# A change to a kernel

A Trainium2 kernel in Tile for eight cores. Each change is traced through the code before it is run; then its result is given, and at the end why.

## The inputs

From the reference program:

~~~python
kernel_name = 'mk_xattn_ffn_d1_seqx_r2_6991c6'
~~~

The reference program's inputs, by name, type and shape, before any split over the cores:

~~~text
x: bfloat16 [4, 1024, 512]
ctx_1024: bfloat16 [4, 1024, 512]
L0_xattn_Wq: bfloat16 [512, 512]
L0_xattn_bq: bfloat16 [512]
L0_xattn_Wk: bfloat16 [512, 512]
L0_xattn_bk: bfloat16 [512]
L0_xattn_Wv: bfloat16 [512, 512]
L0_xattn_bv: bfloat16 [512]
L0_xattn_Wo: bfloat16 [512, 512]
L0_xattn_bo: bfloat16 [512]
L0_ffn_clip_x: bfloat16 [1]
L0_ffn_clip_down: bfloat16 [1]
L0_ffn_w_gate: bfloat16 [1408, 512]
L0_ffn_w_up: bfloat16 [1408, 512]
L0_ffn_w_down: bfloat16 [512, 1408]
~~~

## The kernel

This version passes the check below.

~~~python
import ml_dtypes
import numpy as np
import concourse.bass as bass
import concourse.tile as tile
from concourse import mybir
from concourse.libnrt import (
    PhysicalAddress,
    get_dma_mask_from_physical,
    logical_to_physical_core_id,
)
F32 = mybir.dt.float32
BF16 = mybir.dt.bfloat16
I8 = mybir.dt.int8
ALU = mybir.AluOpType
ACTF = mybir.ActivationFunctionType
AX = mybir.AxisListType
I32 = mybir.dt.int32
BIG = 1.0e25
ENG = mybir.EngineType
D = 512
H = 16
DH = 32
SCALE = DH ** -0.5
NI = 11
NPBF = ml_dtypes.bfloat16
def input_shard_spec():
    b = ("core_a", "core_b")
    e = ("core_a", "core_b", "hbm")
    return {
        "x": (b, None, None),
        "ctx_1024": (b, None, None),
        "L0_ffn_w_down": (e, None),
    }
def kernel(tc, ins, outs):
    nc = tc.nc
    out = outs[0]
    x, ctx = ins["x"], ins["ctx_1024"]
    group = [list(range(8))]
    def core_target(arm, rank):
        base = arm.logical - arm.logical % 8
        phys = logical_to_physical_core_id(base + rank, arm.node_id_4, trn_type="TRN2")
        pa = PhysicalAddress.from_phys(phys, node_id=arm.node_id_4)
        mask = get_dma_mask_from_physical(int(arm) % 128, phys)
        return pa, mask
    pid = nc.partition_id()
    par = pid % 2
    from contextlib import ExitStack
    with ExitStack() as es:
        sb = es.enter_context(tc.sbuf_pool(name="sb", bufs=1))
        dr = None
        def T(shape, dt, name, **kw):
            return sb.tile(shape, dt, name=name, **kw)
        kT_own = T([128, 4, 512], BF16, "kT_own")
        kT_par = T([128, 4, 512], BF16, "kT_par")
        v_own = T([128, 4, H, DH + 1], BF16, "v_own")
        v_par = T([128, 4, H, DH + 1], BF16, "v_par")
        wgu_all = T([128, 8, 3, 4, 128], BF16, "wgu_all")
        wd_all = T([128, 8, NI, 64], BF16, "wd_all")
        mx1_all = T([1, 8, 1], F32, "mx1_all")
        mx2_all = T([1, 8, 1], F32, "mx2_all")
        outg = [T([128, 8, 512], BF16, f"outg{t}") for t in range(4)]
        chunks = [(0, 0, 256), (0, 256, 512), (1, 0, 512), (2, 0, 512), (3, 0, 512)]
        cc = es.enter_context(
            tc.collective(
                replica_groups=group,
                shared_outs=[kT_par[:], v_par[:], wgu_all[:], wd_all[:], mx1_all[:], mx2_all[:]]
                + [o[:] for o in outg],
                sems=7 + len(chunks),
            )
        )
        s_k0, s_k1, s_v, s_wgu, s_wd, s_m1, s_m2, *s_out = cc.sems
        c_in = T([128, 4, D], BF16, "c_in")
        x_in = T([128, 4, D], BF16, "x_in")
        cv = ctx[0].rearrange("(s p h) d -> h p s d", h=2, p=128)
        xv = x[0].rearrange("(s p h) d -> h p s d", h=2, p=128)
        wts = {}
        def load_w(n, eng):
            w = T([128, 4, D], BF16, n, tag=n)
            eng.dma_start(out=w[:], in_=ins["L0_xattn_" + n][:, :].rearrange("(k p) n -> p k n", p=128))
            wts[n] = w
        id_d = nc.inline_tensor(np.eye(128, dtype=np.float32).astype(NPBF), name="id_tab")
        warm = T([128, 512], BF16, "warm")
        nc.vector.memset(warm[:], 0.0)
        with tc.manual_schedule(engines={ENG.SP, ENG.Activation}):
            idf_d = nc.inline_tensor(np.eye(128, dtype=np.float32), name="idf_tab")
            ident = T([128, 128], BF16, "ident")
            for arm in tc.SwitchCoreId([ENG.SP, ENG.Activation], n=512):
                hh = arm.logical % 2
                for src, dst in ((xv, x_in), (cv, c_in)):
                    for q0, eng in ((0, nc.sync), (2, nc.scalar)):
                        eng.dma_start(out=dst[:, q0 : q0 + 2], in_=src[hh, :, q0 : q0 + 2])
                    if src is xv:
                        nc.sync.dma_start(out=ident[:], in_=id_d[:, :])
            load_w("Wk", nc.scalar)
            bqT = T([128, 4], BF16, "bqT")
            bkT = T([128, 4], BF16, "bkT")
            nc.sync.dma_start(out=bkT[:], in_=ins["L0_xattn_bk"][:].rearrange("(g p) -> p g", p=128))
            nc.sync.dma_start(out=bqT[:], in_=ins["L0_xattn_bq"][:].rearrange("(g p) -> p g", p=128))
            load_w("Wq", nc.sync)
            load_w("Wv", nc.sync)
            bv_b = T([128, D], BF16, "bv_b")
            bo_b = T([128, D], BF16, "bo_b")
            nc.sync.dma_start(out=bv_b[:], in_=ins["L0_xattn_bv"][:].unsqueeze(0).broadcast_to([128, D]))
            wg_in = T([128, 3, D], BF16, "wg_in")
            wd_in = T([64, 128 * NI], BF16, "wd_in")
            for arm in tc.SwitchCoreId([ENG.SP], n=512):
                rk = arm.logical % 8
                r6 = rk % 6
                for m, n, r0 in ((0, "L0_ffn_w_gate", 128 * rk), (1, "L0_ffn_w_up", 128 * rk),
                                 (2, "L0_ffn_w_gate" if r6 < 3 else "L0_ffn_w_up", 1024 + 128 * (r6 % 3))):
                    nc.sync.dma_start(out=wg_in[:, m], in_=ins[n][r0 : r0 + 128, :])
            nc.sync.dma_start(out=wd_in[:], in_=ins["L0_ffn_w_down"][:, :])
            load_w("Wo", nc.sync)
            nc.sync.dma_start(out=bo_b[:], in_=ins["L0_xattn_bo"][:].unsqueeze(0).broadcast_to([128, D]))
            clipv = T([128, 2], BF16, "clipv")
            nc.sync.dma_start(out=clipv[:, 0:1], in_=ins["L0_ffn_clip_x"][:].unsqueeze(0).broadcast_to([128, 1]))
            nc.sync.dma_start(out=clipv[:, 1:2], in_=ins["L0_ffn_clip_down"][:].unsqueeze(0).broadcast_to([128, 1]))
            mk = np.zeros((2, 128, 2, 128), np.float32)
            for hh in range(2):
                for ti, kh in enumerate((hh, 1 - hh)):
                    kk = kh + 2 * np.arange(128)[:, None]
                    qq = hh + 2 * np.arange(128)[None, :]
                    mk[hh, :, ti, :] = (qq >= kk)
            mk_d = nc.inline_tensor(mk.reshape(2, 128, 256).astype(NPBF), name="mk_tab")
            mask = T([128, 2, 128], BF16, "mask")
            nc.sync.dma_start(
                out=mask[:].rearrange("p t q -> p (t q)"),
                in_=mk_d[:, :, :][bass.ds(par, 1)].rearrange("o p q -> (o p) q"),
            )
            identf = T([128, 128], F32, "identf")
            nc.sync.dma_start(out=identf[:], in_=idf_d[:, :])
        ones1 = T([1, 128], F32, "ones1")
        nc.vector.memset(ones1[:], 1.0)
        ones1b = T([1, 128], BF16, "ones1b")
        nc.vector.memset(ones1b[:], 1.0)
        onesp = T([128, 1], F32, "onesp")
        nc.vector.memset(onesp[:], 1.0)
        mhalf = T([128, 4], F32, "mhalf")
        nc.vector.memset(mhalf[:], -0.5)
        psA = ExitStack()
        psS = psA.enter_context(tc.psum_pool(name="psS", bufs=2))
        psN = psA.enter_context(tc.psum_pool(name="psN", bufs=2))
        psP = psA.enter_context(tc.psum_pool(name="psP", bufs=2))
        qp = es.enter_context(tc.sbuf_pool(name="qp", bufs=2))
        frA = ExitStack()
        pb = frA.enter_context(tc.sbuf_pool(name="pb", bufs=8))
        def pp(shape, dt):
            return psP.tile(shape, dt, name="pp", tag="pp")
        nacc = [0]
        def pa(shape, dt):
            nacc[0] += 1
            return pp(shape, dt) if nacc[0] % 2 else psN.tile(shape, dt, name="acc", tag="acc")
        def transp(src_blocks, dst, evac, alloc=None):
            pt = (alloc or pp)([128, 4, 128], BF16)
            for k, s in enumerate(src_blocks):
                nc.tensor.transpose(pt[:, k, :], s, ident[:])
            evac(dst, pt[:])
        def ev_dve(dst, src):
            nc.vector.tensor_copy(out=dst, in_=src)
        def ev_act(dst, src):
            nc.scalar.copy(out=dst, in_=src)
        def partner_send(dst, src, sem):
            for arm in tc.SwitchCoreId([ENG.Pool], n=512):
                r = arm.logical % 8
                pa, msk = core_target(arm, r ^ 1)
                cc.remote_dma(dst, src, remote_sem=sem, pid=pa.pnc, routing_id=pa.rid, dma_engine_mask=msk)
        def ln_rs(mv, rs, t0, nt, pfx):
            ve = T([128, 4], F32, pfx + f"_ve{t0}")
            nc.vector.tensor_scalar(out=ve[:, t0 : t0 + nt], in0=mv[:, t0 : t0 + nt, 1], scalar1=1e-5, scalar2=None, op0=ALU.add)
            nc.gpsimd.tensor_tensor(out=rs[:, t0 : t0 + nt], in0=ve[:, t0 : t0 + nt], in1=mhalf[:, t0 : t0 + nt], op=ALU.pow)
        cT = T([128, 4, 512], BF16, "cT")
        mv1 = T([128, 4, 2], F32, "mv1")
        rs1 = T([128, 4], F32, "rs1")
        st1 = T([128, 4, 6], F32, "st1")
        xn = T([128, 4, D], BF16, "xn")
        xnT = T([128, 4, 512], BF16, "xnT")
        qbd = T([128, 4, H, 128], BF16, "qbd")
        xres = T([128, 4, D], F32, "xres")
        bkf = T([128, 4], F32, "bkf")
        sig = T([128, 2], F32, "sig")
        kTs = (kT_own, kT_par)
        vs = (v_own, v_par)
        rd_all = T([128, 4, H], F32, "rd_all")
        x1 = xres
        st2 = T([128, 4, 6], F32, "st2")
        mv2 = T([128, 4, 2], F32, "mv2")
        rs2 = T([128, 4], F32, "rs2")
        xn2 = T([128, 4, D], BF16, "xn2", tag="Wv")
        xnT2 = T([128, 4, 512], BF16, "xnT2", tag="Wk")
        pm1 = T([128, 5], F32, "pm1")
        def k_proj(m):
            pk = pp([128, 512], F32) if m >= 2 else psS.tile([128, 512], F32, name="sc", tag="sc")
            for k in range(4):
                nc.tensor.matmul(pk[:], lhsT=wts["Wk"][:, k, 128 * m : 128 * m + 128], rhs=cT[:, k, :],
                                 start=(k == 0), stop=(k == 3))
            nc.scalar.activation(out=kT_own[:, m, :], in_=pk[:], func=ACTF.Identity, bias=bkf[:, m : m + 1])
        def k_send(m, sem):
            partner_send(kT_par[:, m : m + 2], kT_own[:, m : m + 2], sem)
            cc.wait_inc(sem, 16, acquire=[kT_par[:, m : m + 2]])
        def q_proj(m):
            pq = pp([128, 512], F32)
            for k in range(4):
                nc.tensor.matmul(pq[:], lhsT=wts["Wq"][:, k, 128 * m : 128 * m + 128], rhs=xnT[:, k, :],
                                 start=(k == 0), stop=(k == 3))
            qT = qp.tile([128, 4, 128], BF16, name="qT", tag="qT")
            nc.vector.tensor_scalar(out=qT[:], in0=pq[:].rearrange("p (t q) -> p t q", q=128), scalar1=bqT[:, m : m + 1],
                                    scalar2=None, op0=ALU.add)
            for j in range(4):
                r = slice(32 * j, 32 * j + 32)
                nc.vector.tensor_copy(out=qbd[r, :, 4 * m + j, :], in_=qT[r])
        def v_proj(t):
            pv_ = pp([128, 512], F32)
            for k in range(4):
                nc.tensor.matmul(pv_[:], lhsT=cT[:, k, 128 * t : 128 * t + 128], rhs=wts["Wv"][:, k, :],
                                 start=(k == 0), stop=(k == 3))
            nc.vector.tensor_tensor(out=v_own[:, t, :, 0:DH], in0=pv_[:].rearrange("p (h d) -> p h d", d=DH),
                                    in1=bv_b[:].rearrange("p (h d) -> p h d", d=DH), op=ALU.add)
        def v_send():
            partner_send(v_par[:], v_own[:], s_v)
            cc.wait_inc(s_v, 16, acquire=[v_par[:]])
        units = []
        for hf in range(2):
            units += [(s, g, s) for s in range(3) for g in (2 * hf, 2 * hf + 1)]
            units += [(3, g, s) for g in (2 * hf, 2 * hf + 1) for s in (3, 0, 1, 2)]
        NU = len(units)
        Ps, accs, a_t = {}, {}, {}
        def scores(i):
            qt, g, seg = units[i]
            sc = psS.tile([128, 2, 4, 128], F32, name="sc", tag="sc")
            for ti in range(2):
                nc.tensor.matmul(sc[:, ti], lhsT=kTs[ti][:, g, 128 * seg : 128 * seg + 128], rhs=qbd[:, qt, 4 * g : 4 * g + 4, :],
                                 start=True, stop=True)
            P = pb.tile([128, 2, 4, 128], BF16, name="P", tag="P")
            nc.scalar.activation(out=P[:], in_=sc[:], func=ACTF.Exp, scale=SCALE)
            if qt == 3 and seg == 3:
                nc.gpsimd.tensor_tensor(out=P[:], in0=P[:], in1=mask[:].unsqueeze(2).broadcast_to([128, 2, 4, 128]), op=ALU.mult)
            Ps[i] = P
        def pv(i):
            P = Ps.pop(i)
            qt, g, seg = units[i]
            first_seg = seg == (3 if qt == 3 else qt)
            last_seg = seg == (2 if qt == 3 else qt)
            hf = g // 2
            if g % 2 == 0 and first_seg:
                accs[0] = psN.tile([128, 8, DH + 1], F32, name="acc", tag="acc")
            acc = accs[0]
            for j in range(4):
                for ti in range(2):
                    nc.tensor.matmul(acc[:, 4 * (g % 2) + j, :], lhsT=P[:, ti, j, :], rhs=vs[ti][:, seg, 4 * g + j, :],
                                     start=(g % 2 == 0 and first_seg and j == 0 and ti == 0), stop=(last_seg and ti == 1),
                                     skip_group_check=True)
            if last_seg and g % 2 == 1:
                if hf == 0:
                    a_t[qt] = pb.tile([128, 512], BF16, name="a_t", tag="a_t", bufs=4)
                rd = rd_all[:, qt, 8 * hf : 8 * hf + 8]
                nc.vector.reciprocal(out=rd, in_=acc[:, :, DH])
                nc.vector.tensor_tensor(out=a_t[qt][:, 256 * hf : 256 * hf + 256].rearrange("p (h d) -> p h d", d=DH),
                                        in0=acc[:, :, 0:DH], in1=rd.unsqueeze(2).broadcast_to([128, 8, DH]), op=ALU.mult)
        aTs, po_ = {}, {}
        def o_a(t, k0=0, k1=4, on_act=False):
            if k0 == 0:
                aTs[t] = pb.tile([128, 4, 128], BF16, name="aT", tag="aT", bufs=3)
            pt = pp([128, 4, 128], BF16)
            for k in range(k0, k1):
                nc.tensor.transpose(pt[:, k, :], a_t[t][:, 128 * k : 128 * k + 128], ident[:])
            (ev_act if on_act else ev_dve)(aTs[t][:, k0:k1], pt[:, k0:k1])
        def o_mm(t, g0, g1, first):
            for g in range(g0, g1):
                nc.tensor.matmul(po_[t][:], lhsT=aTs[t][:, g, :], rhs=wts["Wo"][:, g, :], start=(first and g == 0), stop=(g == 3))
        def o_stats(t, src):
            nc.vector.bn_stats(out=st2[:, t, :], in_=src)
            nc.vector.bn_aggr(out=mv2[:, t, :], in_=st2[:, t, :])
            ln_rs(mv2, rs2, t, 1, "ln2")
        def o_b(t):
            po_[t] = pp([128, 512], F32)
            o_mm(t, 0, 4, True)
            nc.vector.tensor_tensor(out=x1[:, t, :], in0=po_[t][:], in1=xres[:, t, :], op=ALU.add)
            o_stats(t, x1[:, t, :])
        def o_c(t):
            nc.vector.tensor_scalar(out=xn2[:, t, :], in0=x1[:, t, :], scalar1=mv2[:, t, 0:1], scalar2=rs2[:, t : t + 1],
                                    op0=ALU.subtract, op1=ALU.mult)
            nc.vector.tensor_reduce(out=pm1[:, t : t + 1], in_=xn2[:, t, :], axis=AX.X, op=ALU.max, apply_absolute_value=True)
        def o_d(t):
            transp([xn2[:, t, 128 * k : 128 * k + 128] for k in range(4)], xnT2[:, :, 128 * t : 128 * t + 128], ev_dve)
        mxw = T([128, 3], F32, "mxw")
        scw = T([128, 3], F32, "scw")
        inw = T([128, 3], F32, "inw")
        w8 = T([128, 3, D], I8, "w8")
        wq = T([128, 3, D], BF16, "wq")
        own_gu = T([128, 3, 4, 128], BF16, "wgu_own")
        mxd = T([64, 1], F32, "mxd")
        scd = T([64, 1], F32, "scd")
        ind = T([64, 1], F32, "ind")
        wd8 = T([64, 128 * NI], I8, "wd8")
        wdq = T([64, 128 * NI], BF16, "wdq")
        own_d = T([128, NI, 64], BF16, "wd_own")
        def gu_max(m):
            nc.vector.tensor_reduce(out=mxw[:, m : m + 1], in_=wg_in[:, m], axis=AX.X, op=ALU.max, apply_absolute_value=True)
        def gu_scale():
            nc.vector.tensor_scalar(out=scw[:], in0=mxw[:], scalar1=1.0 / 127.0, scalar2=None, op0=ALU.mult)
            nc.vector.reciprocal(out=inw[:], in_=scw[:])
        def gu_quant(m):
            nc.vector.tensor_scalar(out=w8[:, m], in0=wg_in[:, m], scalar1=inw[:, m : m + 1], scalar2=None, op0=ALU.mult)
            nc.vector.tensor_scalar(out=wq[:, m], in0=w8[:, m], scalar1=scw[:, m : m + 1], scalar2=None, op0=ALU.mult)
        def gu_tr(m):
            transp([wq[:, m, 128 * k : 128 * k + 128] for k in range(4)], own_gu[:, m], ev_dve)
        def gu_send():
            inc = cc.remote_dma_broadcast_einops(
                wgu_all[:].rearrange("p r m k c -> p r (m k c)"), own_gu[:].rearrange("p m k c -> p (m k c)"),
                remote_sem=s_wgu, repeat="R p c -> S p R c")
            cc.wait_inc(s_wgu, inc, acquire=[wgu_all[:]])
        def d_quant():
            nc.vector.tensor_reduce(out=mxd[:], in_=wd_in[:], axis=AX.X, op=ALU.max, apply_absolute_value=True)
            nc.vector.tensor_scalar(out=scd[:], in0=mxd[:], scalar1=1.0 / 127.0, scalar2=None, op0=ALU.mult)
            nc.vector.reciprocal(out=ind[:], in_=scd[:])
            nc.vector.tensor_scalar(out=wd8[:], in0=wd_in[:], scalar1=ind[:], scalar2=None, op0=ALU.mult)
            nc.vector.tensor_scalar(out=wdq[:], in0=wd8[:], scalar1=scd[:], scalar2=None, op0=ALU.mult)
        def d_tr():
            for t0, n in ((0, 8), (8, 3)):
                pt = pp([128, 8, 64], BF16)
                for i in range(n):
                    t = t0 + i
                    nc.tensor.transpose(pt[:, i, :], wdq[:, 128 * t : 128 * t + 128], ident[0:64, 0:64])
                nc.vector.tensor_copy(out=own_d[:, t0 : t0 + n, :], in_=pt[:, 0:n, :])
        def d_send():
            inc = cc.remote_dma_broadcast_einops(
                wd_all[:].rearrange("p r t c -> p r (t c)"), own_d[:].rearrange("p t c -> p (t c)"),
                remote_sem=s_wd, repeat="R p c -> S p R c")
            cc.wait_inc(s_wd, inc, acquire=[wd_all[:]])
        def clip_scales():
            nc.scalar.activation(out=sig[:], in_=clipv[:], func=ACTF.Exp, scale=-1.0)
            nc.vector.tensor_scalar(out=sig[:], in0=sig[:], scalar1=1.0, scalar2=None, op0=ALU.add)
            nc.vector.reciprocal(out=sig[:], in_=sig[:])
            nc.vector.tensor_scalar(out=sig[:], in0=sig[:], scalar1=1.0 / 127.0, scalar2=None, op0=ALU.mult)
        def warm_pe(n):
            pw = pp([128, 512], F32)
            for _ in range(n):
                nc.tensor.matmul(pw[:], lhsT=warm[:, 0:128], rhs=warm[:], start=True, stop=True)
        gmin = T([128, 1], F32, "gmin")
        gsum = T([128, 1], F32, "gsum")
        gok = T([128, 1], F32, "gok")
        unsafe = T([1, 1], I32, "unsafe")
        def guard_flags():
            flat = rd_all[:].rearrange("p t h -> p (t h)")
            nc.vector.tensor_reduce(out=gmin[:], in_=flat, axis=AX.X, op=ALU.min)
            nc.vector.tensor_reduce(out=gsum[:], in_=flat, axis=AX.X, op=ALU.add)
            nc.vector.tensor_scalar(out=gok[:], in0=gmin[:], scalar1=1.0 / BIG, scalar2=None, op0=ALU.is_gt)
            nc.vector.scalar_tensor_tensor(out=gok[:], in0=gsum[:], scalar=BIG, in1=gok[:], op0=ALU.is_lt, op1=ALU.mult)
        def guard_count():
            pc = pp([1, 1], F32)
            nc.tensor.matmul(pc[:], lhsT=onesp[:], rhs=gok[:], start=True, stop=True)
            nc.vector.tensor_scalar(out=unsafe[:], in0=pc[:], scalar1=127.5, scalar2=None, op0=ALU.is_lt)
        def redo_attention():
            mT = pb.tile([128, 2, 128], F32, name="mT", tag="mT", bufs=1)
            pt = pp([128, 2, 128], BF16)
            for ti in range(2):
                nc.tensor.transpose(pt[:, ti, :], mask[:, ti, :], ident[:])
            nc.vector.tensor_scalar(out=mT[:], in0=pt[:], scalar1=1.0, scalar2=1.0e30, op0=ALU.subtract, op1=ALU.mult)
            a_f = pb.tile([128, 4, 512], BF16, name="a_f", tag="a_f", bufs=1)
            with tc.For_i(0, H, 1) as h:
                for qt in range(4):
                    segs = (0, 1, 2, 3) if qt == 3 else (qt,)
                    n = len(segs)
                    ps = psS.tile([128, 4, 2, 128], F32, name="sc", tag="sc")
                    for si, seg in enumerate(segs):
                        for ti in range(2):
                            nc.tensor.matmul(
                                ps[:, si, ti, :],
                                lhsT=qbd[:, qt, bass.ds(h, 1), :].rearrange("p o q -> p (o q)"),
                                rhs=kTs[ti][:, bass.ds(h // 4, 1), 128 * seg : 128 * seg + 128].rearrange("p o q -> p (o q)"),
                                start=True, stop=True)
                    if qt == 3:
                        nc.vector.tensor_tensor(out=ps[:, 3], in0=ps[:, 3], in1=mT[:], op=ALU.add)
                    sm = pb.tile([128, 4], F32, name="sm", tag="sm", bufs=2)
                    nc.vector.tensor_reduce(out=sm[:, 0:1], in_=ps[:, 0:n], axis=AX.XYZ, op=ALU.max)
                    nc.vector.tensor_scalar(out=sm[:, 1:2], in0=sm[:, 0:1], scalar1=-SCALE, scalar2=None, op0=ALU.mult)
                    Pq = pb.tile([128, 4, 2, 128], BF16, name="P", tag="P")
                    nc.scalar.activation(out=Pq[:, 0:n], in_=ps[:, 0:n], func=ACTF.Exp, bias=sm[:, 1:2], scale=SCALE,
                                         accum_out=sm[:, 2:3])
                    nc.vector.reciprocal(out=sm[:, 3:4], in_=sm[:, 2:3])
                    pT = pp([128, 4, 2, 128], BF16)
                    for si in range(n):
                        for ti in range(2):
                            nc.tensor.transpose(pT[:, si, ti, :], Pq[:, si, ti, :], ident[:])
                    PT = pb.tile([128, 4, 2, 128], BF16, name="P", tag="P")
                    nc.vector.tensor_copy(out=PT[:, 0:n], in_=pT[:, 0:n])
                    acc = psN.tile([128, DH], F32, name="acc", tag="acc")
                    for si, seg in enumerate(segs):
                        for ti in range(2):
                            nc.tensor.matmul(acc[:], lhsT=PT[:, si, ti, :],
                                             rhs=vs[ti][:, seg, bass.ds(h, 1), 0:DH].rearrange("p o d -> p (o d)"),
                                             start=(si == 0 and ti == 0), stop=(si == n - 1 and ti == 1))
                    nc.vector.tensor_scalar(out=a_f[:, qt, bass.ds(h * DH, DH)], in0=acc[:], scalar1=sm[:, 3:4], scalar2=None,
                                            op0=ALU.mult)
            with tc.For_i(0, 4, 1) as qv:
                def at(ap):
                    return ap[:, bass.ds(qv, 1)].rearrange("p o d -> p (o d)")
                aT = pb.tile([128, 4, 128], BF16, name="aT", tag="aT", bufs=3)
                transp([a_f[:, bass.ds(qv, 1), 128 * k : 128 * k + 128].rearrange("p o d -> p (o d)") for k in range(4)],
                       aT[:], ev_act)
                po = pp([128, 512], F32)
                nc.tensor.matmul(po[:], lhsT=ident[:], rhs=at(x_in), start=True, stop=False)
                nc.tensor.matmul(po[:], lhsT=ones1b[:], rhs=bo_b[0:1, :], start=False, stop=False)
                for g in range(4):
                    nc.tensor.matmul(po[:], lhsT=aT[:, g, :], rhs=wts["Wo"][:, g, :], start=False, stop=(g == 3))
                nc.scalar.copy(out=at(x1), in_=po[:])
                st = pb.tile([128, 12], F32, name="st", tag="st", bufs=1)
                nc.vector.bn_stats(out=st[:, 0:6], in_=po[:])
                nc.vector.bn_aggr(out=st[:, 6:8], in_=st[:, 0:6])
                nc.vector.tensor_scalar(out=st[:, 8:9], in0=st[:, 7:8], scalar1=1e-5, scalar2=None, op0=ALU.add)
                nc.gpsimd.tensor_tensor(out=st[:, 9:10], in0=st[:, 8:9], in1=mhalf[:, 0:1], op=ALU.pow)
                nc.vector.tensor_scalar(out=at(xn2), in0=po[:], scalar1=st[:, 6:7], scalar2=st[:, 9:10],
                                        op0=ALU.subtract, op1=ALU.mult)
                nc.vector.tensor_reduce(out=pm1[:, bass.ds(qv, 1)], in_=at(xn2), axis=AX.X, op=ALU.max,
                                        apply_absolute_value=True)
                transp([xn2[:, bass.ds(qv, 1), 128 * k : 128 * k + 128].rearrange("p o d -> p (o d)") for k in range(4)],
                       xnT2[:, :, bass.ds(qv * 128, 128)], ev_act)
        with tc.manual_schedule(engines={ENG.PE, ENG.Activation, ENG.DVE, ENG.Pool}):
            warm_pe(14)
            nc.gpsimd.memset(qbd[:, :, 0:4, :], 0.0)
            nc.gpsimd.memset(qbd[:, :, 4:8, :], 0.0)
            nc.gpsimd.memset(v_own[:, :, :, DH : DH + 1], 1.0)
            for t0 in (0, 2):
                for t in range(t0, t0 + 2):
                    nc.vector.bn_stats(out=st1[:, t, :], in_=x_in[:, t, :])
                for t in range(t0, t0 + 2):
                    nc.vector.bn_aggr(out=mv1[:, t, :], in_=st1[:, t, :])
                ln_rs(mv1, rs1, t0, 2, "ln1")
            nc.gpsimd.tensor_copy(out=bkf[:], in_=bkT[:])
            def x_norm(t):
                nc.vector.tensor_scalar(out=xn[:, t, :], in0=x_in[:, t, :], scalar1=mv1[:, t, 0:1], scalar2=rs1[:, t : t + 1],
                                        op0=ALU.subtract, op1=ALU.mult)
            def x_tr(t, ev):
                transp([xn[:, t, 128 * k : 128 * k + 128] for k in range(4)], xnT[:, :, 128 * t : 128 * t + 128], ev, pa)
            x_norm(0)
            x_norm(1)
            for t in range(4):
                transp([c_in[:, t, 128 * k : 128 * k + 128] for k in range(4)], cT[:, :, 128 * t : 128 * t + 128],
                       ev_dve if t % 2 else ev_act, pa)
            x_norm(2)
            x_norm(3)
            x_tr(0, ev_act)
            x_tr(1, ev_dve)
            k_proj(0)
            x_tr(2, ev_act)
            x_tr(3, ev_dve)
            k_proj(1)
            k_send(0, s_k0)
            nc.gpsimd.memset(qbd[:, :, 8:12, :], 0.0)
            nc.gpsimd.memset(qbd[:, :, 12:16, :], 0.0)
            q_proj(0)
            q_proj(1)
            def x_res(t):
                nc.gpsimd.tensor_tensor(out=xres[:, t, :], in0=x_in[:, t, :], in1=bo_b[:], op=ALU.add)
            v_proj(0)
            after = {
                0: [lambda: v_proj(1)],
                1: [lambda: v_proj(2), lambda: gu_max(0)],
                2: [lambda: v_proj(3), v_send, lambda: gu_max(1), lambda: gu_max(2), gu_scale],
                3: [lambda: k_proj(2), lambda: gu_quant(0)],
                4: [lambda: k_proj(3), lambda: k_send(2, s_k1), lambda: gu_quant(1)],
                5: [lambda: q_proj(2), lambda: gu_quant(2)],
                6: [lambda: q_proj(3)],
                7: [lambda: gu_tr(0)],
                8: [lambda: gu_tr(1)],
                9: [lambda: gu_tr(2), gu_send, clip_scales],
                10: [lambda: x_res(0), lambda: x_res(1), lambda: x_res(2)],
                11: [d_quant],
                15: [d_tr, d_send],
            }
            after.update({
                19: [lambda: o_a(0, on_act=True)],
                21: [lambda: o_b(0), lambda: o_a(1, on_act=True)],
                23: [lambda: o_b(1), lambda: o_a(2, on_act=True), lambda: o_c(0)],
                25: [lambda: o_b(2), lambda: o_d(0), lambda: o_c(1)],
                26: [lambda: o_a(3, 0, 2)],
                27: [lambda: o_c(2)],
            })
            npv = 0
            for i in range(NU):
                scores(i)
                lag = 7 if i < 7 else max(3, 7 - (i - 6))
                while npv < i - lag + 1:
                    pv(npv)
                    npv += 1
                for f in after.get(i, []):
                    f()
            while npv < NU:
                pv(npv)
                npv += 1
            sg1 = T([1, 2, 128], F32, "sg1")
            for m in range(2):
                nc.vector.tensor_copy(out=sg1[:, m], in_=sig[0:1, m : m + 1].broadcast_to([1, 128]))
            po = po_[3] = pp([128, 512], F32)
            nc.tensor.matmul(po[:], lhsT=ident[:], rhs=x_in[:, 3, :], start=True, stop=False)
            nc.tensor.matmul(po[:], lhsT=ones1b[:], rhs=bo_b[0:1, :], start=False, stop=False)
            o_mm(3, 0, 2, False)
            o_a(3, 2, 4)
            guard_flags()
            loc3 = T([128, 1], F32, "loc3")
            nc.vector.tensor_reduce(out=loc3[:], in_=pm1[:, 0:3], axis=AX.X, op=ALU.max)
            o_mm(3, 2, 4, False)
            nc.scalar.copy(out=x1[:, 3, :], in_=po[:])
            o_stats(3, po[:])
            o_d(1)
            guard_count()
            o_d(2)
            dx = T([128, 512], F32, "dx", tag="cT")
            dmax = T([128, 1], F32, "dmax")
            loc = T([128, 1], F32, "m1_loc")
            nc.vector.tensor_scalar(out=dx[:], in0=x1[:, 3, :], scalar1=mv2[:, 3, 0:1], scalar2=None, op0=ALU.subtract)
            nc.vector.tensor_reduce(out=dmax[:], in_=dx[:], axis=AX.X, op=ALU.max, apply_absolute_value=True)
            nc.vector.tensor_scalar(out=loc[:], in0=dmax[:], scalar1=rs2[:, 3:4], scalar2=loc3[:], op0=ALU.mult, op1=ALU.max)
            snd1 = T([1, 1], F32, "snd1")
            def part_max(loc, snd, mk_ps):
                pt = mk_ps([1, 128], F32)
                nc.tensor.transpose(pt[:], loc[:], identf[:])
                nc.vector.tensor_reduce(out=snd[:], in_=pt[:], axis=AX.X, op=ALU.max)
            warm_pe(2)
            part_max(loc, snd1, pp)
            nc.vector.tensor_scalar(out=xn2[:, 3, :], in0=dx[:], scalar1=rs2[:, 3:4], scalar2=None, op0=ALU.mult)
            transp([xn2[:, 3, 128 * k : 128 * k + 128] for k in range(4)], xnT2[:, :, 384:512], ev_act)
            bad = nc.values_load(unsafe[0:1, 0:1], min_val=0, max_val=1)
            with tc.If(bad > 0):
                redo_attention()
                nc.vector.tensor_reduce(out=loc[:], in_=pm1[:, 0:4], axis=AX.X, op=ALU.max)
                part_max(loc, snd1, pp)
            def exchange(snd, allbuf, sem, pfx, mk_ps, sg1, fill):
                inc = cc.remote_dma_broadcast_einops(allbuf[:], snd[:], remote_sem=sem, repeat="R p c -> S p R c")
                cc.wait_inc(sem, inc, acquire=[allbuf[:]])
                fill()
                pb_ = mk_ps([128, 8], F32)
                nc.tensor.matmul(pb_[:], lhsT=sg1, rhs=allbuf[:].rearrange("p r c -> p (r c)"), start=True, stop=True)
                gm = T([128, 1], F32, pfx + "_gm")
                nc.vector.tensor_reduce(out=gm[:], in_=pb_[:], axis=AX.X, op=ALU.max)
                return gm
            scr = T([128, 1], F32, "scr")
            nc.scalar.activation(out=scr[:], in_=mhalf[:, 0:1], func=ACTF.Silu)
            s1 = exchange(snd1, mx1_all, s_m1, "m1", pp, sg1[:, 0], lambda: warm_pe(3))
            i1 = T([128, 1], F32, "i1")
            nc.vector.reciprocal(out=i1[:], in_=s1[:])
            xq8 = T([128, 4, 512], I8, "xq8")
            xqT = T([128, 4, 512], BF16, "xqT", tag="Wq")
            for k in (1, 3):
                nc.scalar.activation(out=xq8[:, k], in_=xnT2[:, k], func=ACTF.Copy, scale=i1[:])
            for k in (0, 1, 2, 3):
                if k % 2 == 0:
                    nc.vector.tensor_scalar(out=xq8[:, k], in0=xnT2[:, k], scalar1=i1[:], scalar2=None, op0=ALU.mult)
                nc.vector.tensor_copy(out=xqT[:, k], in_=xq8[:, k])
        psA.close()
        frA.close()
        psB = es.enter_context(tc.psum_pool(name="psB", bufs=1))
        gp = es.enter_context(tc.sbuf_pool(name="gp", bufs=3))
        hT = gp.tile([128, NI, 512], BF16, name="hT", bufs=1)
        pm2 = T([128, NI], F32, "pm2")
        nb = 0
        def bank(shape, name):
            nonlocal nb
            nb += 1
            return psB.tile(shape, F32, name=f"{name}{nb}", tag=f"b{(nb - 1) % 7}")
        def mxbank(shape, dt):
            return psB.tile(shape, dt, name="mx", tag="mx")
        def wtile(m, k, t):
            if t < 8:
                return wgu_all[:, t, m, k, :]
            return wgu_all[:, t - 8 + 3 * m, 2, k, :]
        def ffn_act(t, pg, pu):
            sg = gp.tile([128, 512], F32, name="sg", tag="sg")
            nc.scalar.activation(out=sg[:], in_=pg[:], func=ACTF.Silu, scale=s1[:])
            nc.vector.tensor_tensor(out=hT[:, t, :], in0=pu[:], in1=sg[:], op=ALU.mult)
            nc.vector.tensor_reduce(out=pm2[:, t : t + 1], in_=hT[:, t, :], axis=AX.X, op=ALU.max, apply_absolute_value=True)
        with tc.manual_schedule(engines={ENG.PE, ENG.Activation, ENG.DVE}):
            for ts in ((0, 1),) + tuple((t,) for t in range(2, NI)):
                banks = {(t, m): bank([128, 512], "pgu") for t in ts for m in range(2)}
                if len(ts) > 1:
                    order = [(k, t, m) for k in range(4) for t in ts for m in range(2)]
                else:
                    order = [(k, t, m) for t in ts for m in range(2) for k in range(4)]
                for k, t, m in order:
                    nc.tensor.matmul(banks[t, m][:], lhsT=wtile(m, k, t), rhs=xqT[:, k, :], start=(k == 0), stop=(k == 3))
                for t in ts:
                    ffn_act(t, banks[t, 0], banks[t, 1])
            def warm_b(n):
                pw = mxbank([128, 512], F32)
                for _ in range(n):
                    nc.tensor.matmul(pw[:], lhsT=warm[:, 0:128], rhs=warm[:], start=True, stop=True)
            loc2 = T([128, 1], F32, "loc2")
            snd2 = T([1, 1], F32, "snd2")
            nc.vector.tensor_reduce(out=loc2[:], in_=pm2[:], axis=AX.X, op=ALU.max)
            part_max(loc2, snd2, mxbank)
            u2 = exchange(snd2, mx2_all, s_m2, "m2", mxbank, sg1[:, 1], lambda: warm_b(5))
            warm_b(3)
            s2 = T([128, 1], F32, "s2")
            i2 = T([128, 1], F32, "i2")
            nc.vector.reciprocal(out=i2[:], in_=u2[:])
            nc.vector.tensor_tensor(out=s2[:], in0=u2[:], in1=s1[:], op=ALU.mult)
        ov = out[:, :, :].rearrange("b (s p h) d -> s p b h d", h=2, p=128)
        for ci, (q, n0, n1) in enumerate(chunks):
            qs = slice(128 * q, 128 * q + 128)
            if n0 == 0:
                h8 = gp.tile([128, NI, 128], I8, name="h8", tag="h8")
                for a, b, on_act in ((0, 6, False), (6, NI, True)) if q == 0 else ((0, NI, True),):
                    if on_act:
                        nc.scalar.activation(out=h8[:, a:b], in_=hT[:, a:b, qs], func=ACTF.Copy, scale=i2[:])
                    else:
                        nc.vector.tensor_scalar(out=h8[:, a:b], in0=hT[:, a:b, qs], scalar1=i2[:], scalar2=None, op0=ALU.mult)
                    nc.vector.tensor_copy(out=hT[:, a:b, qs], in_=h8[:, a:b])
                ot = gp.tile([128, 512], BF16, name="ot", tag="ot", bufs=4)
            pd = bank([128, 512], "pd")
            for t in range(NI):
                nc.tensor.matmul(pd[:, 0 : n1 - n0], lhsT=hT[:, t, qs], rhs=wd_all[:, n0 // 64 : n1 // 64, t, :],
                                 start=(t == 0), stop=(t == NI - 1))
            nc.vector.scalar_tensor_tensor(out=ot[:, n0:n1], in0=pd[:, 0 : n1 - n0], scalar=s2[:], in1=x1[:, q, n0:n1],
                                           op0=ALU.mult, op1=ALU.add)
            for arm in tc.SwitchCoreId([ENG.Pool, ENG.SP], n=512):
                r = arm.logical % 8
                if r == 0:
                    nc.sync.dma_start(out=ov[q][:, 0, 0, n0:n1], in_=ot[:, n0:n1])
                    cc.wait_inc(s_out[ci], 80, acquire=[outg[q][:, :, n0:n1]])
                    if n1 - n0 == 512:
                        nc.sync.dma_start(out=ov[q][:, 1:4].rearrange("p b h d -> p b (h d)"),
                                          in_=outg[q][:, 2:8].rearrange("p (b h) d -> p b (h d)", h=2))
                    else:
                        for b in range(1, 4):
                            nc.sync.dma_start(out=ov[q][:, b, :, n0:n1], in_=outg[q][:, 2 * b : 2 * b + 2, n0:n1])
                    nc.sync.dma_start(out=ov[q][:, 0, 1, n0:n1], in_=outg[q][:, 1, n0:n1])
                else:
                    pa, msk = core_target(arm, 0)
                    cc.remote_dma(outg[q][:, r, n0:n1], ot[:, n0:n1], remote_sem=s_out[ci], pid=pa.pnc, routing_id=pa.rid,
                                  dma_engine_mask=msk)
~~~

## The check

Each version is built for the chip and then run in the instruction-level simulator with its race detector on. The run must end, and the outputs must be finite and agree with the reference within bounds. A version can fail by a data race, a semaphore race, a deadlock, NaN or inf, wrong values, a read of memory that it has not written, or a refusal by the build. The simulator fills memory that was never written with NaN and refuses most reads of bytes that still belong to an earlier tile. Tile gives a tile its slot at its first write; tiles of one tag take their slots in the order in which the code first writes them, while other ready work may be reordered; a deadlock over slots is found when the kernel is built.

## Change 1, to the kernel above

~~~diff
--- before.py
+++ after.py
@@ -59,7 +59,7 @@
         mx1_all = T([1, 8, 1], F32, "mx1_all")
         mx2_all = T([1, 8, 1], F32, "mx2_all")
         outg = [T([128, 8, 512], BF16, f"outg{t}") for t in range(4)]
-        chunks = [(0, 0, 256), (0, 256, 512), (1, 0, 512), (2, 0, 512), (3, 0, 512)]
+        chunks = [(q, n0, n0 + 256) for q in range(4) for n0 in (0, 256)]
         cc = es.enter_context(
             tc.collective(
                 replica_groups=group,
@@ -259,7 +259,7 @@
         aTs, po_ = {}, {}
         def o_a(t, k0=0, k1=4, on_act=False):
             if k0 == 0:
-                aTs[t] = pb.tile([128, 4, 128], BF16, name="aT", tag="aT", bufs=3)
+                aTs[t] = pb.tile([128, 4, 128], BF16, name="aT", tag="aT", bufs=4)
             pt = pp([128, 4, 128], BF16)
             for k in range(k0, k1):
                 nc.tensor.transpose(pt[:, k, :], a_t[t][:, 128 * k : 128 * k + 128], ident[:])
@@ -277,11 +277,12 @@
             nc.vector.tensor_tensor(out=x1[:, t, :], in0=po_[t][:], in1=xres[:, t, :], op=ALU.add)
             o_stats(t, x1[:, t, :])
         def o_c(t):
-            nc.vector.tensor_scalar(out=xn2[:, t, :], in0=x1[:, t, :], scalar1=mv2[:, t, 0:1], scalar2=rs2[:, t : t + 1],
+            nc.gpsimd.tensor_scalar(out=xn2[:, t, :], in0=x1[:, t, :], scalar1=mv2[:, t, 0:1], scalar2=rs2[:, t : t + 1],
                                     op0=ALU.subtract, op1=ALU.mult)
+        def o_m(t):
             nc.vector.tensor_reduce(out=pm1[:, t : t + 1], in_=xn2[:, t, :], axis=AX.X, op=ALU.max, apply_absolute_value=True)
         def o_d(t):
-            transp([xn2[:, t, 128 * k : 128 * k + 128] for k in range(4)], xnT2[:, :, 128 * t : 128 * t + 128], ev_dve)
+            transp([xn2[:, t, 128 * k : 128 * k + 128] for k in range(4)], xnT2[:, :, 128 * t : 128 * t + 128], ev_act)
         mxw = T([128, 3], F32, "mxw")
         scw = T([128, 3], F32, "scw")
         inw = T([128, 3], F32, "inw")
@@ -327,11 +328,14 @@
                 wd_all[:].rearrange("p r t c -> p r (t c)"), own_d[:].rearrange("p t c -> p (t c)"),
                 remote_sem=s_wd, repeat="R p c -> S p R c")
             cc.wait_inc(s_wd, inc, acquire=[wd_all[:]])
+        sg1 = T([1, 2, 128], F32, "sg1")
         def clip_scales():
             nc.scalar.activation(out=sig[:], in_=clipv[:], func=ACTF.Exp, scale=-1.0)
             nc.vector.tensor_scalar(out=sig[:], in0=sig[:], scalar1=1.0, scalar2=None, op0=ALU.add)
             nc.vector.reciprocal(out=sig[:], in_=sig[:])
             nc.vector.tensor_scalar(out=sig[:], in0=sig[:], scalar1=1.0 / 127.0, scalar2=None, op0=ALU.mult)
+            for m in range(2):
+                nc.gpsimd.tensor_copy(out=sg1[:, m], in_=sig[0:1, m : m + 1].broadcast_to([1, 128]))
         def warm_pe(n):
             pw = pp([128, 512], F32)
             for _ in range(n):
@@ -395,7 +399,7 @@
             with tc.For_i(0, 4, 1) as qv:
                 def at(ap):
                     return ap[:, bass.ds(qv, 1)].rearrange("p o d -> p (o d)")
-                aT = pb.tile([128, 4, 128], BF16, name="aT", tag="aT", bufs=3)
+                aT = pb.tile([128, 4, 128], BF16, name="aT", tag="aT", bufs=4)
                 transp([a_f[:, bass.ds(qv, 1), 128 * k : 128 * k + 128].rearrange("p o d -> p (o d)") for k in range(4)],
                        aT[:], ev_act)
                 po = pp([128, 512], F32)
@@ -469,12 +473,12 @@
                 15: [d_tr, d_send],
             }
             after.update({
-                19: [lambda: o_a(0, on_act=True)],
-                21: [lambda: o_b(0), lambda: o_a(1, on_act=True)],
-                23: [lambda: o_b(1), lambda: o_a(2, on_act=True), lambda: o_c(0)],
-                25: [lambda: o_b(2), lambda: o_d(0), lambda: o_c(1)],
-                26: [lambda: o_a(3, 0, 2)],
-                27: [lambda: o_c(2)],
+                19: [lambda: o_a(0)],
+                20: [lambda: o_a(3, 0, 2)],
+                21: [lambda: o_b(0), lambda: o_a(1), lambda: o_c(0)],
+                23: [lambda: o_m(0), lambda: o_b(1), lambda: o_a(2), lambda: o_c(1)],
+                25: [lambda: o_m(1)],
+                27: [lambda: o_b(2), lambda: o_c(2)],
             })
             npv = 0
             for i in range(NU):
@@ -488,36 +492,34 @@
             while npv < NU:
                 pv(npv)
                 npv += 1
-            sg1 = T([1, 2, 128], F32, "sg1")
-            for m in range(2):
-                nc.vector.tensor_copy(out=sg1[:, m], in_=sig[0:1, m : m + 1].broadcast_to([1, 128]))
             po = po_[3] = pp([128, 512], F32)
             nc.tensor.matmul(po[:], lhsT=ident[:], rhs=x_in[:, 3, :], start=True, stop=False)
             nc.tensor.matmul(po[:], lhsT=ones1b[:], rhs=bo_b[0:1, :], start=False, stop=False)
             o_mm(3, 0, 2, False)
             o_a(3, 2, 4)
             guard_flags()
+            o_m(2)
+            o_mm(3, 2, 4, False)
+            for t in range(3):
+                o_d(t)
             loc3 = T([128, 1], F32, "loc3")
-            nc.vector.tensor_reduce(out=loc3[:], in_=pm1[:, 0:3], axis=AX.X, op=ALU.max)
-            o_mm(3, 2, 4, False)
-            nc.scalar.copy(out=x1[:, 3, :], in_=po[:])
             o_stats(3, po[:])
-            o_d(1)
-            guard_count()
-            o_d(2)
             dx = T([128, 512], F32, "dx", tag="cT")
             dmax = T([128, 1], F32, "dmax")
             loc = T([128, 1], F32, "m1_loc")
-            nc.vector.tensor_scalar(out=dx[:], in0=x1[:, 3, :], scalar1=mv2[:, 3, 0:1], scalar2=None, op0=ALU.subtract)
+            nc.vector.tensor_scalar(out=dx[:], in0=po[:], scalar1=mv2[:, 3, 0:1], scalar2=None, op0=ALU.subtract)
             nc.vector.tensor_reduce(out=dmax[:], in_=dx[:], axis=AX.X, op=ALU.max, apply_absolute_value=True)
+            nc.scalar.copy(out=x1[:, 3, :], in_=po[:])
+            nc.vector.tensor_reduce(out=loc3[:], in_=pm1[:, 0:3], axis=AX.X, op=ALU.max)
             nc.vector.tensor_scalar(out=loc[:], in0=dmax[:], scalar1=rs2[:, 3:4], scalar2=loc3[:], op0=ALU.mult, op1=ALU.max)
             snd1 = T([1, 1], F32, "snd1")
             def part_max(loc, snd, mk_ps):
                 pt = mk_ps([1, 128], F32)
                 nc.tensor.transpose(pt[:], loc[:], identf[:])
                 nc.vector.tensor_reduce(out=snd[:], in_=pt[:], axis=AX.X, op=ALU.max)
-            warm_pe(2)
+            warm_pe(5)
             part_max(loc, snd1, pp)
+            guard_count()
             nc.vector.tensor_scalar(out=xn2[:, 3, :], in0=dx[:], scalar1=rs2[:, 3:4], scalar2=None, op0=ALU.mult)
             transp([xn2[:, 3, 128 * k : 128 * k + 128] for k in range(4)], xnT2[:, :, 384:512], ev_act)
             bad = nc.values_load(unsafe[0:1, 0:1], min_val=0, max_val=1)
@@ -536,7 +538,8 @@
                 return gm
             scr = T([128, 1], F32, "scr")
             nc.scalar.activation(out=scr[:], in_=mhalf[:, 0:1], func=ACTF.Silu)
-            s1 = exchange(snd1, mx1_all, s_m1, "m1", pp, sg1[:, 0], lambda: warm_pe(3))
+            s1 = exchange(snd1, mx1_all, s_m1, "m1", pp, sg1[:, 0], lambda: warm_pe(8))
+            warm_pe(3)
             i1 = T([128, 1], F32, "i1")
             nc.vector.reciprocal(out=i1[:], in_=s1[:])
             xq8 = T([128, 4, 512], I8, "xq8")
@@ -552,7 +555,7 @@
         psB = es.enter_context(tc.psum_pool(name="psB", bufs=1))
         gp = es.enter_context(tc.sbuf_pool(name="gp", bufs=3))
         hT = gp.tile([128, NI, 512], BF16, name="hT", bufs=1)
-        pm2 = T([128, NI], F32, "pm2")
+        pm2 = T([128, NI + 1], F32, "pm2")
         nb = 0
         def bank(shape, name):
             nonlocal nb
@@ -564,11 +567,12 @@
             if t < 8:
                 return wgu_all[:, t, m, k, :]
             return wgu_all[:, t - 8 + 3 * m, 2, k, :]
-        def ffn_act(t, pg, pu):
+        def ffn_act(t, pg, pu, c0, c1):
             sg = gp.tile([128, 512], F32, name="sg", tag="sg")
-            nc.scalar.activation(out=sg[:], in_=pg[:], func=ACTF.Silu, scale=s1[:])
-            nc.vector.tensor_tensor(out=hT[:, t, :], in0=pu[:], in1=sg[:], op=ALU.mult)
-            nc.vector.tensor_reduce(out=pm2[:, t : t + 1], in_=hT[:, t, :], axis=AX.X, op=ALU.max, apply_absolute_value=True)
+            nc.scalar.activation(out=sg[:, c0:c1], in_=pg[:, c0:c1], func=ACTF.Silu, scale=s1[:])
+            nc.vector.tensor_tensor(out=hT[:, t, c0:c1], in0=pu[:, c0:c1], in1=sg[:, c0:c1], op=ALU.mult)
+            c = t + (1 if c0 else 0)
+            nc.vector.tensor_reduce(out=pm2[:, c : c + 1], in_=hT[:, t, c0:c1], axis=AX.X, op=ALU.max, apply_absolute_value=True)
         with tc.manual_schedule(engines={ENG.PE, ENG.Activation, ENG.DVE}):
             for ts in ((0, 1),) + tuple((t,) for t in range(2, NI)):
                 banks = {(t, m): bank([128, 512], "pgu") for t in ts for m in range(2)}
@@ -576,19 +580,24 @@
                     order = [(k, t, m) for k in range(4) for t in ts for m in range(2)]
                 else:
                     order = [(k, t, m) for t in ts for m in range(2) for k in range(4)]
-                for k, t, m in order:
-                    nc.tensor.matmul(banks[t, m][:], lhsT=wtile(m, k, t), rhs=xqT[:, k, :], start=(k == 0), stop=(k == 3))
-                for t in ts:
-                    ffn_act(t, banks[t, 0], banks[t, 1])
+                for c0, c1 in ((0, 256), (256, 512)) if ts[0] == NI - 1 else ((0, 512),):
+                    if c0:
+                        banks = {(t, m): bank([128, 512], "pgu") for t in ts for m in range(2)}
+                    for k, t, m in order:
+                        nc.tensor.matmul(banks[t, m][:, c0:c1], lhsT=wtile(m, k, t), rhs=xqT[:, k, c0:c1], start=(k == 0),
+                                         stop=(k == 3))
+                    for t in ts:
+                        ffn_act(t, banks[t, 0], banks[t, 1], c0, c1)
             def warm_b(n):
                 pw = mxbank([128, 512], F32)
                 for _ in range(n):
                     nc.tensor.matmul(pw[:], lhsT=warm[:, 0:128], rhs=warm[:], start=True, stop=True)
             loc2 = T([128, 1], F32, "loc2")
             snd2 = T([1, 1], F32, "snd2")
+            warm_b(4)
             nc.vector.tensor_reduce(out=loc2[:], in_=pm2[:], axis=AX.X, op=ALU.max)
             part_max(loc2, snd2, mxbank)
-            u2 = exchange(snd2, mx2_all, s_m2, "m2", mxbank, sg1[:, 1], lambda: warm_b(5))
+            u2 = exchange(snd2, mx2_all, s_m2, "m2", mxbank, sg1[:, 1], lambda: warm_b(8))
             warm_b(3)
             s2 = T([128, 1], F32, "s2")
             i2 = T([128, 1], F32, "i2")
@@ -599,7 +608,7 @@
             qs = slice(128 * q, 128 * q + 128)
             if n0 == 0:
                 h8 = gp.tile([128, NI, 128], I8, name="h8", tag="h8")
-                for a, b, on_act in ((0, 6, False), (6, NI, True)) if q == 0 else ((0, NI, True),):
+                for a, b, on_act in ((0, 3, False), (3, 7, True), (7, NI, False)) if q == 0 else ((0, NI, True),):
                     if on_act:
                         nc.scalar.activation(out=h8[:, a:b], in_=hT[:, a:b, qs], func=ACTF.Copy, scale=i2[:])
                     else:
~~~

### Trace

1. Hunks, in order.
 - `chunks` becomes eight (q, 256-column) pieces, so `sems=7 + len(chunks)` goes from 12 to 15.
 - `aT` bufs go from 3 to 4, in both places.
 - `o_c` moves its `tensor_scalar` to gpsimd, its max becomes `o_m`, and `o_d` evacuates by ACT.
 - `sg1` is created before `clip_scales` and filled there on gpsimd.
 - The `after` table is reordered from 19 to 27.
 - The tail is reordered: three `o_d`, then stats, `dx` from `po`, a later `x1` copy, and `guard_count` after `part_max`.
 - Warm counts change, and one `warm_pe(3)` and one `warm_b(4)` are new.
 - `pm2` has 12 columns, `ffn_act` takes columns, and the last FFN tile is split in two bank pairs.
 - The first `h8` split has three parts.

2. Chunks. The list is (0,0,256), (0,256,512), (1,0,256) up to (3,256,512). `*s_out` gets 15-7=8 semaphores, one per chunk, so no two waits share one. Does 80 still hold? The seven senders make 80 together, not 7x16, so the count must come from the masks. The unchanged piece (0,0,256) already had this shape and this count, and the new pieces differ only in q and the offset. `ot` and `h8` are created on `n0 == 0`, four times; `ot` has bufs=4. The second half writes `ot[:, 256:512]` while the first half is being sent: disjoint bytes. Core 0 takes the `else` branch each time: b=1..3 copies rows 2b and 2b+1, and row 1 goes to `ov[q][:, 0, 1]`. All eight rows are covered.

3. Loop table. Units 0-5 are qt 0-2 of half 0, 6-13 are qt 3, 14-19 are qt 0-2 of half 1, 20-27 are qt 3. With lag 3, trip i has issued pv up to i-3.
 - i=19: pv 16; `o_a(0)` needs pv 15.
 - i=20: pv 17; `o_a(3, 0, 2)` reads columns 0-255 of `a_t[3]`, written after pv 13.
 - i=21: pv 18; `o_a(1)` needs 17.
 - i=23: pv 20; `o_a(2)` needs 19.
 
 Every source is written. The aT first writes go 0, 3, 1, 2: four live at most, four slots, and aT 3 can stay until the end.

4. Pool order. At i=21 Pool takes the `rs2` pow for t=0, then `o_c(0)`; at 23 the same for t=1; at 24 the mask product of unit 24. Can that product block what `o_c(1)` needs? `o_c(1)` needs `o_b(1)`, whose matmuls stand on PE at i=23, while pv(24) stands at i=27. The dependences go backward only. `o_c(2)` at 27 waits for `o_b(2)`, on PE just before it, with `aTs[2]` evacuated at 23. No cycle closes.

5. Is the gpsimd `tensor_scalar` legal? Input `x1` is SBUF F32, both scalars are [128,1] F32 in SBUF, the output is BF16 SBUF; the Trainium skill bars GpSimd only from PSUM operands. Whether each ALU op exists there it does not say, but subtract and mult are plain arithmetic. Pool reads of `rs2` stay on the same partitions and Tile emits the waits. `xn2` takes the "Wv" slot with `o_c(0)`; the last reader of Wv is `v_proj(3)` at i=2.

6. `o_m(0)`, `o_m(1)`, `o_m(2)` write `pm1` columns 0-2 before `loc3` reads `pm1[:, 0:3]`. `sg1` is written at i=9 from `sig[0:1]` after its last scaling, under the name the two `exchange` calls use.

7. psP in the tail, two slots. `po_[3]` takes A. `o_a(3, 2, 4)` takes B and DVE frees it. Then come `o_d(0)`, `o_d(1)`, `o_d(2)` while A is still live: its readers `bn_stats`, `dx` and the ACT copy come later, and the ACT copy stands behind the three `ev_act`. Would a strict A, B rotation deadlock? Yes: `o_d(0)` would wait for A, and A for an ACT copy behind the evacuation of `o_d(0)`. But slots come from a free pool, and B is free once the `o_a` evacuation is done. So all three `o_d` go through B in turn, each freed by its `ev_act`. The deadlock needs a rotation that is not how slots are given.

8. DVE in the tail: `guard_flags`, then `o_m(2)`, which waits for Pool's `o_c(2)`; that waits for stats(2), issued earlier on DVE. PE reaches `o_mm(3, 2, 4)` before any `o_d`, so `o_stats(3, po[:])` gets its sum. `dx` reads one PSUM tensor and an SBUF scalar. The ACT copy of `po` and the DVE reads share a bank; Tile orders two engines within one bank, so the collision the Trainium skill's PSUM page describes does not occur. `x1[:, 3]` is written before the If and the residual add.

9. `guard_count` uses `gok`, set by `guard_flags`, and writes `unsafe` before `values_load`. Its pp tile, those of the warms, `part_max` and `transp` are short-lived; by then A is free as well.

10. FFN. `nb` is 20 after t=9. The tile t=10 takes b6, b0 and then b1, b2; pd starts at b3 and the eighth pd is b3 again, after the first pd was read. Matmul columns are `c0:c1`, and each read takes the same columns. Every group has its own bank, so a second start clears no open sum. `pm2` columns: 0..9 whole, 10 for c0=0, 11 for c0=256; all 12 are written before `loc2`. `hT[:, 10]` gets both halves. The `mx` tag has one slot, and `warm_b(4)` releases it before `part_max`.

11. `h8` parts 0-3, 3-7 and 7-11 cover NI=11; each copy back follows its own quantisation.

12. Space, per partition. `sb`: k/v 16640, wgu 24576, wd 11264, outg 32768, inputs 8192, four W 16384, other loads, masks and constants 11008, cT/xn/xnT 12288, qbd 16384, xres 8192, quantiser, sg1 and xq8 16384: 174080. Small tiles, at 32 B padding, are near 2000. `qp` is 2048. `pb`: P 16384, a_t 4096, aT 4096, mT 1024, a_f 4096, sm and st about 128: 29824. The sum is near 207950 against about 208 KiB. Later `gp` needs 11264+4224+6144+4096=25728, less than the closed `pb`. It fits.

13. Weighing. No certain fault is found. The riskiest new access is `o_d(0)` taking a psP slot while `po_[3]` is live; it is closed by slots being given from the free pool and by the `ev_dve` of `o_a(3, 2, 4)` that frees the other one. Left over is a small doubt over gpsimd operand rules. The forecast is that it passes.

Verdict before the run: it passes the check (chance of passing: 83 in 100).

### Result

The version passed the check.

## Why change 1 passed

A near version read memory that it had not written, or went out of bounds:

~~~text
concourse.bass_interp.WorkerFailure: Worker process crashed during simulation: 1 (exit code 1), 2 (exit code 1), 3 (exit code 1), 4 (exit code 1), 5 (exit code 1), 6 (exit code 1), 7 (exit code 1), 8 (exit code 1)
Worker 1 raised RuntimeError: Attempt to read data for sbuf tensor pm2_6834 (id: 146) accessed memory that's partially uninitialized
(The other workers' errors are in this exception's `raised`, and on stderr.)
~~~

From that version to this one:

~~~diff
--- before.py
+++ after.py
@@ -581,5 +581,7 @@
                 else:
                     order = [(k, t, m) for t in ts for m in range(2) for k in range(4)]
-                for c0, c1 in ((0, 256), (256, 512)) if t == NI - 1 else ((0, 512),):
+                for c0, c1 in ((0, 256), (256, 512)) if ts[0] == NI - 1 else ((0, 512),):
+                    if c0:
+                        banks = {(t, m): bank([128, 512], "pgu") for t in ts for m in range(2)}
                     for k, t, m in order:
                         nc.tensor.matmul(banks[t, m][:, c0:c1], lhsT=wtile(m, k, t), rhs=xqT[:, k, c0:c1], start=(k == 0),
~~~

It could most easily have broken at the twelfth column of `pm2`. `T([128, NI + 1], F32, "pm2")` has columns 0 to 11, and `loc2` reduces all of `pm2[:]`. Column 11 has one writer: `ffn_act` at t=10 with c0=256, through `c = t + (1 if c0 else 0)`. So the split must run on the last trip. The test `if ts[0] == NI - 1` reads the current trip's tuple, (10,), so both halves run and columns 10 and 11 are written.

The near version tested `t == NI - 1`. A comprehension's `t` does not leak, so that `t` is the one left by an earlier loop: 9 from the trip before when ts is (10,). The test is never true in that loop. The last trip then ran once over (0, 512), wrote all of `hT[:, 10]` but only column 10 of `pm2`, and the reduction met column 11 unwritten. This fits the message, "pm2_6834 ... partially uninitialized"; the message does not name the column or the reading instruction.

The deciding rule is the checker's refusal to read unwritten memory, shown by the message; the stale name is seen in the code. The second `bank` pair is not needed for that write.

On a chip. No chip run of this version is shown, and a pass in the simulator leaves that open.

The trace in hindsight. The forecast was right. Step 10 decided it: it counted twelve columns and found writers for 0 to 9, 10 and 11, and its bank count b6, b0, b1, b2, then b3 recounts correctly. It took the split for granted and never quoted `ts[0] == NI - 1`, the condition on which column 11 rests, while step 13 named the psP slots as the riskiest place. Step 5's open doubt over subtract and mult on gpsimd, and step 7's reliance on free-pool slots, are settled for build and simulator by the pass; step 2's inference that 80 comes from the masks rested on unprinted code. Step 12's 2000 bytes for small tiles was an estimate.

To carry over. When a change adds a column that only one special trip writes and a later reduction reads whole, check that the condition for that trip tests a variable of the current trip and not a name left by an earlier loop.
